# A change to a kernel

A Trainium2 kernel in raw Bass. Each change is traced through the code before it is run; then its result is given, and at the end why.

## The inputs

From the reference program:

~~~python
kernel_name = 'mk_sandwich_d4_jaxref_r4_fef1c5'
~~~

The reference program's inputs, by name, type and shape:

~~~text
L0_attn_x: float32 [8, 512, 256]
L0_attn_norm1_w: float32 [256]
L0_attn_norm2_w: float32 [256]
L0_attn_conv_w: float32 [256, 4]
L0_attn_conv_b: float32 [256]
L0_attn_wq: float32 [256, 256]
L0_attn_wk: float32 [256, 256]
L0_attn_wv: float32 [256, 256]
L0_attn_wb: float32 [256, 16]
L0_attn_wa: float32 [256, 16]
L0_attn_wo: float32 [256, 256]
L0_attn_wg: float32 [256, 691]
L0_attn_wu: float32 [256, 691]
L0_attn_wd: float32 [691, 256]
L0_ffn_router_w: float32 [256, 16]
L0_ffn_wg_r: float32 [16, 256, 64]
L0_ffn_wu_r: float32 [16, 256, 64]
L0_ffn_wd_r: float32 [16, 64, 256]
L0_ffn_wg_s: float32 [2, 256, 128]
L0_ffn_wu_s: float32 [2, 256, 128]
L0_ffn_wd_s: float32 [2, 128, 256]
L1_attn_fw_in_w: float32 [1024, 256]
L1_attn_fw_conv_w: float32 [512, 1, 4]
L1_attn_fw_conv_b: float32 [512]
L1_attn_fw_xproj_w: float32 [48, 512]
L1_attn_fw_dt_w: float32 [512, 16]
L1_attn_fw_dt_b: float32 [512]
L1_attn_fw_Alog: float32 [512, 16]
L1_attn_fw_Dp: float32 [512]
L1_attn_fw_out_w: float32 [256, 512]
L1_attn_bw_in_w: float32 [1024, 256]
L1_attn_bw_conv_w: float32 [512, 1, 4]
L1_attn_bw_conv_b: float32 [512]
L1_attn_bw_xproj_w: float32 [48, 512]
L1_attn_bw_dt_w: float32 [512, 16]
L1_attn_bw_dt_b: float32 [512]
L1_attn_bw_Alog: float32 [512, 16]
L1_attn_bw_Dp: float32 [512]
L1_attn_bw_out_w: float32 [256, 512]
L1_attn_proj_w: float32 [256, 512]
L1_attn_proj_b: float32 [256]
L1_attn_ln_w: float32 [256]
L1_attn_ln_b: float32 [256]
L1_ffn_router_w: float32 [8, 256]
L1_ffn_w1: float32 [8, 512, 256]
L1_ffn_w2: float32 [8, 256, 512]
L2_attn_W_hash: float32 [256, 16]
L2_attn_W_q: float32 [256, 256]
L2_attn_b_q: float32 [256]
L2_attn_W_v: float32 [256, 256]
L2_attn_b_v: float32 [256]
L2_attn_W_o: float32 [256, 256]
L2_attn_b_o: float32 [256]
L2_ffn_CB: float32 [256, 256]
L2_ffn_SCB: float32 [256]
L2_ffn_bias: float32 [256]
L3_attn_w_attn: float32 [256, 768]
L3_attn_w_proj: float32 [256, 256]
L3_attn_decay_raw: float32 [16]
L3_ffn_w_freq_real: float32 [256, 256]
L3_ffn_w_freq_imag: float32 [256, 256]
L3_ffn_bias: float32 [256]
~~~

## The kernel

This version passes the check below. Parts that the changes do not touch are left out, as marked.

~~~python
from contextlib import ExitStack
import numpy as np
import concourse.bass as bass
from concourse import mybir
F32 = mybir.dt.float32
BF16 = mybir.dt.bfloat16
I32 = mybir.dt.int32
U32 = mybir.dt.uint32
ALU = mybir.AluOpType
ACT = mybir.ActivationFunctionType
AX = mybir.AxisListType
P = 128
BATCH, SEQ, DIM = 8, 512, 256
TPB = SEQ // P
NT = BATCH * TPB
KC = DIM // P
# ... lines 17 to 27 left out
    def link(self, ins):
        self.mark(ins)
        self.wait()
# ... lines 31 to 52 left out
        sb = lambda name, shape, dt=F32: ctx.enter_context(nc.sbuf_tensor(name, shape, dt))
        self.X = sb("X", [P, NT, DIM])
        self.ident = sb("ident", [P, P])
# ... lines 56 to 69 left out
    chain.mark(dve.scalar_tensor_tensor(out=y, in0=t, scalar=1.5, in1=y, op0=ALU.subtract, op1=ALU.mult))
# ... lines 71 to 78 left out
def norm_stage(dve, chain, core, tiles, stage, eps=LN_EPS):
# ... lines 80 to 101 left out
        last = dve.tensor_scalar(xn[:, j, :], tiles[j], core.mv[:, j, 0:1], core.rs[:, 0, j:j + 1], ALU.subtract, ALU.mult)
# ... lines 103 to 106 left out
def back_stage(dve, chain, core, b, y, stage, y_read=None):
# ... lines 108 to 112 left out
        last = dve.tensor_scalar(core.tmp[:, j, :], y[:, j, :], core.mv[:, j, 0:1], core.rs[:, 0, j:j + 1],
                                 ALU.subtract, ALU.mult)
# ... lines 115 to 122 left out
def back(dve, chain, core, b, y, y_read=None):
# ... lines 124 to 134 left out
    core.first_loaded, core.x_loaded = (ctx.enter_context(nc.semaphore(n)) for n in ("first_loaded", "x_loaded"))
# ... lines 136 to 152 left out
def epilogue(core, out_dram, rows=range(BATCH)):
# ... lines 154 to 160 left out
def delta_project(core, qkv, gates, conv_w_dram, conv_b_dram, norm_w_dram, w_dram):
    nc = core.nc
    name = "proj"
    K = conv_w_dram.shape[1]
    HEADS, HD = 16, 16
    QK = 2 * DIM
    with ExitStack() as ctx:
        sb = lambda n, shape, dt=F32: ctx.enter_context(nc.sbuf_tensor(f"{name}_{n}", shape, dt))
        ps = lambda n, shape: ctx.enter_context(nc.psum_tensor(f"{name}_{n}", shape, F32))
        sem = Signals(nc, ctx, name)
        xn = sb("xn", [P, TPB, DIM])
        xs = sb("xs", [P, KC, K - 1 + SEQ])
        conv = sb("conv", [P, KC, SEQ])
        xc = sb("xc", [P, KC, SEQ])
        cw, cb, nw = sb("cw", [P, KC, K]), sb("cb", [P, KC]), sb("nw", [P, KC])
# ... lines 176 to 182 left out
        loaded, consts = sem("loaded"), sem("consts")
        xn_ready, turned, xs_ready, conv_ready, xc_ready = (sem(n) for n in ("xn_ready", "turned", "xs_ready", "conv_ready", "xc_ready"))
# ... lines 185 to 259 left out
        def _(dve):
# ... lines 261 to 275 left out
            def convolve(b):
                dve.wait_ge(xs_ready, b + 1)
                wait_from(dve, xc_ready, b)
                for k in range(KC):
                    chain.mark(dve.tensor_scalar(conv[:, k, :], xs[:, k, K - 1:], cw[:, k, K - 1:K], cb[:, k:k + 1], ALU.mult, ALU.add))
                chain.wait()
                for tap in range(K - 1):
                    for k in range(KC):
                        ins = dve.scalar_tensor_tensor(out=conv[:, k, :], in0=xs[:, k, tap:tap + SEQ], scalar=cw[:, k, tap:tap + 1],
                                                       in1=conv[:, k, :], op0=ALU.mult, op1=ALU.add)
                        if tap == K - 2:
                            ins.then_inc(conv_ready, 1)
                        else:
                            chain.mark(ins)
                    if tap < K - 2:
                        chain.wait()
            def lengths(b):
# ... lines 293 to 296 left out
                for c in range(2):
                    part = qkv[:, :, c * HD:(c + 1) * HD, bass.ds(HEADS * b, HEADS)]
                    scale = norm[:, 0, :].rearrange("p (j c h) -> p j c h", j=TPB, c=2)[:, :, c, :]
# ... lines 300 to 324 left out
def delta_recurrence(core, qkv, gates):
    nc = core.nc
    name = "scan"
    HEADS, HD = 16, 16
    SPANS = SEQ // P
    GROUPS = 3 * HD // 4
    G = 4
    TURNS = P // G
    HALF = HD // 2
    with ExitStack() as ctx:
        sb = lambda n, shape, dt=F32: ctx.enter_context(nc.sbuf_tensor(f"{name}_{n}", shape, dt))
        ps = lambda n, shape: ctx.enter_context(nc.psum_tensor(f"{name}_{n}", shape, F32))
# ... lines 337 to 352 left out
        def _(pe):
            for s in range(SPANS):
                for g in range(PER):
                    n = PER * s + g
                    wait_from(pe, taken, n - 3)
                    for i in range(4):
                        if g < GROUPS:
                            src = qkv[:, s, g * 4 + i, :]
                        elif i < 2:
                            src = gates[:, s, i, :]
# ... lines 363 to 373 left out
        def _(act):
            for s in range(SPANS):
                wait_from(act, states_used, TURNS * s)
                for g in range(PER):
                    n = PER * s + g
                    act.wait_ge(sent, n + 1)
                    if g < GROUPS:
                        part, at = (1, 0, 2)[g // 4], g % 4 * 4
# ... lines 382 to 417 left out
        def _(dve):
            chain = Chain(dve, chain_dve)
            chain.mark(dve.memset(states[:, 2 * G - 1, :, :], 0.0))
            def span(s):
# ... lines 422 to 428 left out
                for t in range(P):
# ... lines 430 to 453 left out
                    for i, half in enumerate(halves):
                        after(5 + i)
                        ins = dve.scalar_tensor_tensor(out=states[:, now, half, :], in0=states[:, old, half, :],
# ... lines 457 to 465 left out
def delta_finish(core, o, wo_dram, norm_w_dram, wg_dram, wu_dram, wd_dram):
# ... lines 467 to 469 left out
    HEADS, HD = 16, 16
    I = wg_dram.shape[1]
    NB = -(-I // P)
    sizes = [min(P, I - P * m) for m in range(NB)]
    with ExitStack() as ctx:
        sb = lambda n, shape, dt=F32: ctx.enter_context(nc.sbuf_tensor(f"{name}_{n}", shape, dt))
        ps = lambda n, shape: ctx.enter_context(nc.psum_tensor(f"{name}_{n}", shape, F32))
        sem = Signals(nc, ctx, name)
        xn = sb("xn", [P, TPB, DIM])
# ... lines 479 to 483 left out
        act_g, mid = sb("act_g", [P, 2, SEQ]), sb("mid", [P, 2, SEQ])
# ... lines 485 to 489 left out
        py = ps("py", [P, TPB, DIM])
        loaded = sem("loaded")
        os_ready, o_sent, oT_ready, mix_ready, hn_ready, hn_sent, hnT_ready = (
            sem(n) for n in ("os_ready", "o_sent", "oT_ready", "mix_ready", "hn_ready", "hn_sent", "hnT_ready"))
        gu_ready, silu_ready, mid_ready, y_ready, y_read, chain_dve = (
# ... lines 495 to 505 left out
        LOADS = 16 * (4 + NB)
# ... lines 507 to 516 left out
        def _(pe):
# ... lines 518 to 531 left out
            def row(b, p, first=False, last=False, more=True):
                def up(m):
# ... lines 534 to 536 left out
                    for i, w in enumerate((wg, wu)):
                        for k in range(KC):
                            done = pe.matmul(pgu[0:sizes[m], m % 2, i, :], w[:, k, m * P:m * P + sizes[m]], hnT[:, p, k, :],
                                             start=k == 0, stop=k == KC - 1)
                    done.then_inc(gu_ready, 1)
                def down(m):
# ... lines 543 to 545 left out
                    for j in range(TPB):
                        done = pe.matmul(py[:, j, :], mid[0:sizes[m], m % 2, j * P:(j + 1) * P], wd[0:sizes[m], m, :],
# ... lines 548 to 591 left out
        def _(dve):
# ... lines 593 to 600 left out
            def normalise(b, p, part):
                own = h[:, p]
# ... lines 603 to 619 left out
                else:
# ... lines 621 to 623 left out
                    for j in range(TPB):
                        ins = dve.tensor_scalar(hn[:, j, :], own[:, j, :], rs[:, 0, j:j + 1], None, ALU.mult)
# ... lines 626 to 647 left out
def delta_layer(core, conv_w, conv_b, norm1_w, norm2_w, wqkvba, wo, wg, wu, wd):
    nc = core.nc
    with ExitStack() as ctx:
        qkv = ctx.enter_context(nc.sbuf_tensor("qkv", [P, TPB, 48, P], F32))
        gates = ctx.enter_context(nc.sbuf_tensor("gates", [P, TPB, 2, P], F32))
# ... lines 653 to 655 left out
def wait_from(eng, sem, value):
    if not isinstance(value, int) or value > 0:
        eng.wait_ge(sem, value)
def fused_moe_layer(core, router_dram, wg_dram, wu_dram, wd_dram, spread_dram):
    nc = core.nc
    E = router_dram.shape[1]
    NB = wg_dram.shape[1] // P
# ... lines 663 to 665 left out
    with ExitStack() as ctx:
        sb = lambda n, shape, dt=F32: ctx.enter_context(nc.sbuf_tensor(f"{name}_{n}", shape, dt))
        ps = lambda n, shape: ctx.enter_context(nc.psum_tensor(f"{name}_{n}", shape, F32))
        sem = Signals(nc, ctx, name)
        xn = sb("xn", [P, TPB, DIM])
        xT = sb("xT", [P, 2, KC, SEQ])
# ... lines 672 to 679 left out
        at = sb("at", [P, TPB, 8], U32)
# ... lines 681 to 690 left out
        py = ps("py", [P, TPB, DIM])
        router_loaded, loaded, consts = sem("router_loaded"), sem("loaded"), sem("consts")
        xn_ready, turned, xT_ready = sem("xn_ready"), sem("turned"), sem("xT_ready")
# ... lines 694 to 696 left out
        y_ready, y_read, chain_dve = sem("y_ready"), sem("y_read"), sem("chain_dve")
# ... lines 698 to 713 left out
        def _(pe):
# ... lines 715 to 735 left out
            def row(b, p, first=False, last=False, more=True):
# ... lines 737 to 747 left out
                def down(m):
# ... lines 749 to 751 left out
                    for j in range(TPB):
                        done = pe.matmul(py[:, j, :], hT[:, m % 2, j * P:(j + 1) * P], wd[:, m, :],
# ... lines 754 to 863 left out
def row_stats(dve, chain, core, first, end, ready):
    own = slice(first, end)
# ... lines 866 to 872 left out
    chain.mark(dve.tensor_scalar(v, core.row_mv[:, own, 1], LN_EPS, None, ALU.add))
    rsqrt(dve, chain, y, v, half, t)
    dve.sem_inc(ready, 1)
def finish_stage(dve, chain, core, b, y, rows, stage):
    tiles = [y[:, j, :] for j in range(TPB)]
    wide = lambda i: rows[:, i, :].unsqueeze(1).broadcast_to([P, TPB, DIM])
    chain.wait()
    if stage == 0:
        chain.mark(dve.tensor_tensor(y, y, wide(0), ALU.add))
    elif stage % NORM_STAGES:
        norm_stage(dve, chain, core, tiles, stage % NORM_STAGES - 1)
    else:
# ... lines 885 to 887 left out
        if stage == NORM_STAGES:
            chain.link(dve.tensor_tensor(y, y, wide(1), ALU.mult))
            chain.mark(dve.tensor_tensor(y, y, wide(2), ALU.add))
        else:
            xb = core.X[:, bass.ds(TPB * b, TPB), :]
            chain.mark(dve.tensor_tensor(xb, xb, y, ALU.add))
FINISH_STAGES = 2 * NORM_STAGES + 1
def finish(dve, chain, core, b, y, rows, stages=range(FINISH_STAGES)):
    for stage in stages:
        finish_stage(dve, chain, core, b, y, rows, stage)
def mamba_direction(core, name, flipped, c_dram, part_dram, w, proj_dram, post=None):
    nc = core.nc
    CI = w["Alog"].shape[0] // P
    N = w["Alog"].shape[1]
    R = w["dt_w"].shape[0]
    K = w["conv_w"].shape[1]
    XD = w["xproj_w"].shape[1]
    Q = 2
    NQ = N // Q
    STEPS = NQ * CI
    REUSE = 4
# ... lines 909 to 919 stand in the diff
        ps = lambda n, shape: ctx.enter_context(nc.psum_tensor(f"{name}_{n}", shape, F32))
        sem = Signals(nc, ctx, name)
        in_w, xproj_w, dt_w = sb("in_w", [P, KC, 2 * CI * P]), sb("xproj_w", [P, CI, XD]), sb("dt_w", [R, CI * P])
        out_w, proj = sb("out_w", [P, CI, DIM]), sb("proj", [P, KC, DIM])
# ... lines 924 to 929 stand in the diff
        parts = sb("parts", [P, 2, SEQ], BF16)
        e = sb("e", [P, CI, SEQ])
        rest = e[:, 0, :]
        delta, du = sb("delta", [P, 2, CI, SEQ]), sb("du", [P, 2, CI, SEQ])
# ... lines 934 to 940 stand in the diff
        if post:
            rows = sb("rows", [P, 3, DIM])
        B = ps("B", [P, 2, Q, SEQ])
# ... lines 944 to 956 stand in the diff
        LOADS, LATE_LOADS = 16 * 6, 16 * (4 + (3 if post else 0))
        def time(ap):
            return ap[:, ::-1] if flipped else ap
        def chunk_read_at(s):
            return [c for c in range(CI) if (NQ * (c + 1) - 1 + Y_LAG) % STEPS == s]
        def row_of_chunk(b, c):
            return b if NQ * (c + 1) - 1 + Y_LAG < STEPS else b - 1
        @block.sync
        def _(sp):
            for dst, src in ((alog, w["Alog"]), (in_w, w["in_w"]), (cw, w["conv_w"])):
                sp.dma_start(dst[:, :, :], src.rearrange("(k p) n -> p k n", p=P)).then_inc(loaded, 16)
            with nc.allow_non_contiguous_dma(reason="short vectors"):
                for i, n in enumerate(("conv_b", "dt_b", "Dp")):
                    sp.dma_start(vec[:, i, :], w[n].rearrange("(k p) -> p k", p=P)).then_inc(loaded, 16)
            for dst, src in ((xproj_w, w["xproj_w"]), (out_w, w["out_w"]), (proj, proj_dram)):
                sp.dma_start(dst[:, :, :], src.rearrange("(k p) n -> p k n", p=P)).then_inc(late_loaded, 16)
            sp.dma_start(dt_w[:, :], w["dt_w"]).then_inc(late_loaded, 16)
            if post:
                for i, v in enumerate(post):
                    sp.dma_start(rows[:, i, :], row_of(v).broadcast_to([P, DIM])).then_inc(late_loaded, 16)
            def store_c(b):
                sp.wait_ge(xd_copied, b + 1)
                sp.dma_start(c_dram[b % 2], xd[R:R + N, :]).then_inc(c_stored, 16)
            def row(b):
                sp.wait_ge(c_stored, 16 * (b + 1))
                for s in range(STEPS):
                    q = s % NQ
                    wait_from(sp, hc_ready, STEPS * b + s - RING + 1)
                    sp.dma_start(Cs[:, s % RING, :, :], c_dram[b % 2, Q * q:Q * q + Q, :].rearrange("(a n) t -> a (n t)", a=1)
                                 .broadcast_to([P, Q * SEQ])).then_inc(c_loaded[s % RING], 16)
# ... lines 987 to 1001 left out
            if post:
                sp.wait_ge(log_ready, BATCH)
                sp.dma_start(early, part_dram[:, 0:TPB, :]).then_inc(early_fetched, 16)
            sp.wait_ge(scanned, STEPS * BATCH)
# ... lines 1006 to 1010 left out
        def _(pe):
            def spread_b(b, p, s):
                if s == 0:
                    pe.wait_ge(low_ready, b + 1)
                wait_from(pe, scanned, STEPS * b + s - 1)
                for i in range(Q):
                    last = pe.matmul(B[:, s % 2, i, :], pick[:, Q * (s % NQ) + i, :], parts[:, p, :], start=True, stop=True)
                last.then_inc(b_sent, 1)
            def add_up(b, s):
                c, q = s // NQ, s % NQ
# ... lines 1021 to 1028 stand in the diff
                wait_from(pe, z_read, CI * b)
                transposes(pe, core, xn, pw, turned)
            def inner(b, p, c):
# ... lines 1032 to 1038 stand in the diff
            def gate(b, p, c):
                bank = 1 - c % 2
                if c < 2:
                    pe.wait_ge(dt_read, CI * (b + 1))
                    wait_from(pe, proj_read, 2 * (b - 2) + c + 1)
                else:
                    pe.wait_ge(z_read, CI * b + c - 1)
                for k in range(KC):
                    last = pe.matmul(pw[:, bank, :], in_w[:, k, (CI + c) * P:(CI + c + 1) * P], xT[:, p, k, :], start=k == 0, stop=k == KC - 1)
                last.then_inc(z_ready, 1)
            def xproj(b, p, half):
                pe.wait_ge(u_ready, b + 1)
                if half == 0:
                    wait_from(pe, cat_ready, KC * (b - 2) + 1)
                for c in range(CI // 2 * half, CI // 2 * (half + 1)):
                    last = pe.matmul(pw[0:XD, 0, :], xproj_w[:, c, :], u[:, p, c, :], start=c == 0, stop=c == CI - 1)
                if half == 1:
                    last.then_inc(xd_ready, 1)
            def dt(b, c):
                if c == 0:
                    pe.wait_ge(xd_copied, b + 1)
                    wait_from(pe, cat_ready, KC * (b - 1))
                elif c == 1:
                    pe.wait_ge(xd_read, b + 1)
                else:
                    pe.wait_ge(dt_read, CI * b + c - 1)
                pe.matmul(pw[:, 1 - c % 2, :], dt_w[:, c * P:(c + 1) * P], xd[0:R, :], start=True, stop=True).then_inc(dt_ready, 1)
# ... lines 1066 to 1080 stand in the diff
                bank = 1 - half
                pe.wait_ge(cat_ready, KC * (b + 1))
                if not last:
                    pe.wait_ge(dt_read, CI * (b + 2) + 3 + half)
                for j in (2 * half, 2 * half + 1):
                    for k in range(KC):
                        done = pe.matmul(pw[:, bank, j % 2 * DIM:(j % 2 + 1) * DIM], cat[:, k, j * P:(j + 1) * P], proj[:, k, :],
                                         start=k == 0, stop=k == KC - 1)
                done.then_inc(proj_ready, 1)
            def head(b, p, s):
                if s == PE_AT["turn"]:
                    turn_input(b)
                if s in PE_AT["xi"]:
                    inner(b, p, PE_AT["xi"].index(s))
                if s in PE_AT["xd"]:
                    xproj(b, p, PE_AT["xd"].index(s))
                for c in range(CI):
                    if s == PE_AT["dt"][c]:
                        dt(b, c)
                if s in PE_AT["z"]:
                    gate(b, p, PE_AT["z"].index(s))
            def tail(b, s, last=False):
                if s in PE_AT["out"]:
                    project_out(b, PE_AT["out"].index(s), last)
                if s in PE_AT["proj"]:
                    project(b, PE_AT["proj"].index(s), last)
            def row(b, p, first=False, last=False, more=True):
                for s in range(STEPS):
                    if s + 1 < STEPS:
                        spread_b(b, p, s + 1)
                    elif not last:
# ... lines 1112 to 1114 left out
                    elif not first:
                        add_up(b - 1, s - LAG + STEPS)
                    if not last:
                        head(b + 1, 1 - p, s)
                    if not first:
                        tail(b - 1, s, last)
            for s in range(STEPS):
                if s == PE_AT["xi"][0]:
                    pe.wait_ge(loaded, LOADS)
# ... lines 1124 to 1130 stand in the diff
                add_up(BATCH - 1, s)
            for s in range(STEPS):
                tail(BATCH - 1, s, True)
        @block.scalar
        def _(act):
            chain = Chain(act, chain_act)
            act.wait_ge(loaded, LOADS)
            chain.link(act.activation(A[:, :, :], alog[:, :, :], ACT.Exp))
            chain.link(act.activation(A[:, :, :], A[:, :, :], ACT.Copy, scale=-1.0))
            act.wait_ge(consts, 2)
            chain.restart()
            def decay(b, p, s):
                c, q = s // NQ, s % NQ
                if s == 0:
                    act.wait_ge(delta_ready, b + 1)
                wait_from(act, scanned, STEPS * b + s - RING + 1)
                for i in range(Q):
                    done = act.activation(dA[:, s % RING, i, 1:], delta[:, p, c, 1:], ACT.Exp, scale=A[:, c, Q * q + i:Q * q + i + 1])
                done.then_inc(dA_ready, 1)
            def head(b, p, s):
                if s == ACT_AT["xT"]:
                    act.wait_ge(turned, b + 1)
                    wait_from(act, x_ready, b - 1)
                    for k in range(KC):
                        last = act.activation(time(xT[:, p, k, :]), pw[:, k, :], ACT.Copy)
                    last.then_inc(xT_ready, 1)
                if s in ACT_AT["tap"]:
# ... lines 1158 to 1165 stand in the diff
                if s == ACT_AT["xd"]:
                    act.wait_ge(xd_ready, b + 1)
                    wait_from(act, c_stored, 16 * b)
                    wait_from(act, low_ready, b)
                    act.activation(xd[:, :], pw[0:XD, 0, :], ACT.Copy).then_inc(xd_copied, 1)
                    act.activation(parts[0:XD, p, :], pw[0:XD, 0, :], ACT.Copy).then_inc(xd_read, 1)
                if s == ACT_AT["mid"]:
                    act.wait_ge(high_less, b + 1)
                    act.activation(parts[64:XD, p, :], rest[64:XD, :], ACT.Copy).then_inc(mid_ready, 1)
                for c in range(CI):
                    if s == ACT_AT["dt"][c]:
                        act.wait_ge(dt_ready, CI * b + c + 1)
                        wait_from(act, g_ready, STEPS * (b - 1))
                        act.activation(du[:, p, c, :], pw[:, 1 - c % 2, :], ACT.Identity, bias=vec[:, 1, c:c + 1]).then_inc(dt_read, 1)
                if s == ACT_AT["abs"]:
                    act.wait_ge(dt_read, CI * b + CI)
                    act.wait_ge(low_ready, b + 1)
                    chain.mark(act.activation(e[:, :, :], du[:, p, :, :], ACT.Abs))
                if s == ACT_AT["exp"]:
                    chain.wait()
                    chain.mark(act.activation(e[:, :, :], e[:, :, :], ACT.Exp, scale=-1.0))
                if s == ACT_AT["w"]:
                    chain.wait()
                    act.activation(delta[:, p, :, :], e[:, :, :], ACT.Identity, bias=1.0).then_inc(w_ready, 1)
                if s == ACT_AT["ln"]:
                    act.wait_ge(rest_ready, b + 1)
                    act.activation(delta[:, p, :, :], delta[:, p, :, :], ACT.Ln).then_inc(ln_ready, 1)
# ... lines 1193 to 1199 stand in the diff
                    act.activation(sz[:, p, :, :], sz[:, p, :, :], ACT.Silu).then_inc(sz_ready, 1)
            def tail(b, p, last_row=False):
                if not last_row:
                    act.wait_ge(turned, b + 3)
                wait_from(act, proj_ready, 2 * b)
                for k in range(KC):
                    last = act.activation(cat[:, k, :], time(xT[:, p, k, :]), ACT.Copy)
                last.then_inc(x_ready, 1)
            def row(b, p, first=False, last=False, more=True):
                for s in range(STEPS):
                    if s + AHEAD < STEPS:
                        decay(b, p, s + AHEAD)
                    elif not last:
                        decay(b + 1, 1 - p, s + AHEAD - STEPS)
                    if s == ACT_AT["xT"] and not first:
                        tail(b - 1, 1 - p, last)
                    if not last:
                        head(b + 1, 1 - p, s)
                chain.restart()
            for s in range(STEPS):
                head(0, 0, s)
            chain.restart()
            for s in range(AHEAD):
                decay(0, 0, s)
            rows_in_order(row)
# ... lines 1225 to 1230 stand in the diff
                wait_from(pool, proj_ready, 2 * (b - 2))
                for j in range(TPB):
                    t = TPB * b + j
                    last = pool.tensor_scalar(xn[:, j, :], core.X[:, t, :], core.row_mv[:, t, 0:1], core.row_rs[:, 0, t:t + 1],
                                              ALU.subtract, ALU.mult)
                last.then_inc(xn_ready, 1)
            def split(b, p, s):
                pool.wait_ge(xd_read, b + 1)
                wait_from(pool, log_ready, b)
                pool.wait_ge(consts, 3)
                wait_from(pool, hc_ready, STEPS * (b - 1) + s + 1)
                pool.tensor_tensor(rest[64:XD, :], xd[64:XD, :], parts[64:XD, p, :], ALU.subtract).then_inc(high_less, 1)
                pool.wait_ge(high_less, b + 1)
            def split_low(b, p, s):
                pool.wait_ge(mid_ready, b + 1)
                wait_from(pool, hc_ready, STEPS * (b - 1) + s + 1)
                pool.tensor_tensor(parts[96:XD, p, :], rest[96:XD, :], parts[96:XD, p, :], ALU.subtract).then_inc(low_ready, 1)
                pool.wait_ge(low_ready, b + 1)
            def log1p(b, p):
                pool.wait_ge(ln_ready, b + 1)
                pool.tensor_tensor(delta[:, p, :, :], delta[:, p, :, :], e[:, :, :], ALU.subtract).then_inc(log_ready, 1)
            def drive(b, p, c):
                pool.wait_ge(delta_ready, b + 1)
# ... lines 1254 to 1259 stand in the diff
                    split_low(b, p, s)
                if s == POOL_AT["log"]:
# ... lines 1262 to 1282 stand in the diff
                        normalise(b + 2)
            normalise(0)
            pool.memset(dA[:, :, :, 0:1], 0.0).then_inc(consts, 1)
            pool.memset(parts[:, :, :], 0.0).then_inc(consts, 1)
            spread = lambda at: core.ident_bf[:, at:at + N].unsqueeze(2).broadcast_to([P, N, P])
# ... lines 1288 to 1317 stand in the diff
                                             op0=ALU.subtract, op1=ALU.subtract).then_inc(rest_ready, 1)
                if s == DVE_AT["delta"]:
                    dve.wait_ge(log_ready, b + 1)
                    dve.scalar_tensor_tensor(out=delta[:, p, :, :], in0=du[:, p, :, :], scalar=0.0, in1=delta[:, p, :, :],
                                             op0=ALU.max, op1=ALU.add).then_inc(delta_ready, 1)
# ... lines 1323 to 1331 stand in the diff
                    dve.wait_ge(out_ready, KC * b + k + 1)
                    dve.wait_ge(x_ready, b + 1)
                    dve.tensor_tensor(time(cat[:, k, :]), pw[:, k, :], time(cat[:, k, :]), ALU.add).then_inc(cat_ready, 1)
                if s in DVE_AT["end"]:
                    half = DVE_AT["end"].index(s)
                    dve.wait_ge(proj_ready, 2 * b + half + 1)
                    pp = pw[:, 1 - half, :].rearrange("p (j n) -> p j n", n=DIM)
                    own = y[:, 2 * half:2 * half + 2, :]
                    if not post:
                        wait_from(dve, stored, 16 * b)
                        dve.tensor_copy(own, pp).then_inc(proj_read, 1)
                    else:
                        dve.wait_ge(fetched, 16 * b + 16)
                        dve.tensor_tensor(own, pp, own, ALU.add).then_inc(proj_read, 1)
            def drive(b, p, s):
                c, q = s // NQ, s % NQ
                if q == 0:
                    dve.wait_ge(du_ready, CI * b + c + 1)
                dve.wait_ge(b_sent, STEPS * b + s + 1)
                dve.tensor_tensor(B[:, s % 2, :, :], B[:, s % 2, :, :], du[:, p, c, :].unsqueeze(1).broadcast_to([P, Q, SEQ]),
                                  ALU.mult).then_inc(g_ready, 1)
            def scan(b, s):
                dve.wait_ge(dA_ready, STEPS * b + s + 1)
                wait_from(dve, summed, STEPS * b + s - REUSE + 1)
                dve.wait_ge(g_ready, STEPS * b + s + 1)
                flat = lambda t: t.rearrange("p n t -> p (n t)")
                dve.tensor_tensor_scan(flat(G[:, s % REUSE, :, :]), flat(dA[:, s % RING, :, :]), flat(B[:, s % 2, :, :]), 0.0, ALU.mult, ALU.add
                                       ).then_inc(scanned, 1)
            def row(b, p, first=False, last=False, more=True):
                for s in range(STEPS):
                    drive(b, p, s)
                    for c in chunk_read_at(s):
                        of = row_of_chunk(1, c)
                        if of == 1:
# ... lines 1366 to 1395 left out
    row(0, 0, first=True)
# ... lines 1397 to 1410 left out
def expert_mlp_layer(core, router_dram, w1_dram, w2_dram, part_dram, post):
# ... lines 1412 to 1417 left out
    with ExitStack() as ctx:
        sb = lambda n, shape, dt=F32: ctx.enter_context(nc.sbuf_tensor(f"{name}_{n}", shape, dt))
        ps = lambda n, shape: ctx.enter_context(nc.psum_tensor(f"{name}_{n}", shape, F32))
        sem = Signals(nc, ctx, name)
        xn = sb("xn", [P, TPB, DIM])
        xT = sb("xT", [P, 2, KC, SEQ])
# ... lines 1424 to 1428 left out
        at = sb("at", [P, TPB, 8], U32)
# ... lines 1430 to 1440 left out
        py = ps("py", [P, 2, TPB, DIM])
        loaded, consts = sem("loaded"), sem("consts")
        w_loaded = [sem(f"w_loaded{e}") for e in range(2)]
        xn_ready, turned, xT_ready = sem("xn_ready"), sem("turned"), sem("xT_ready")
        logits_ready, gap_ready, exps_ready = sem("logits_ready"), sem("gap_ready"), sem("exps_ready")
        up_ready, h_ready, y_ready, y_read, chain_dve = sem("up_ready"), sem("h_ready"), sem("y_ready"), sem("y_read"), sem("chain_dve")
# ... lines 1447 to 1467 left out
        def _(pe):
# ... lines 1469 to 1480 left out
            def row(b, p, first=False, last=False, more=True):
                def up(e):
                    for c in range(HC):
                        n = UP * b + HC * e + c
                        wait_from(pe, h_ready, n - 1)
                        for k in range(KC):
                            done = pe.matmul(ph[:, c % 2, :], w1[:, e, k, c * P:(c + 1) * P], xT[:, p, k, :],
                                             start=k == 0, stop=k == KC - 1)
                        done.then_inc(up_ready, 1)
                def down(e):
                    pe.wait_ge(h_ready, UP * b + HC * (e + 1))
                    wait_from(pe, y_read, E * b + e - 1)
                    for j in range(TPB):
                        for c in range(HC):
                            done = pe.matmul(py[:, e % 2, j, :], hT[:, e % 2, c, j * P:(j + 1) * P], w2[:, e, c, :],
# ... lines 1496 to 1536 left out
        def _(dve):
# ... lines 1538 to 1564 left out
            def row(b, p, first=False, last=False, more=True):
                for e in range(E):
                    dve.wait_ge(y_ready, E * b + e + 1)
                    for j in range(TPB):
                        g = gate[:, p, j, e:e + 1]
                        if e == 0:
                            ins = dve.tensor_scalar(acc[:, j, :], py[:, 0, j, :], g, None, ALU.mult)
                        else:
                            ins = dve.scalar_tensor_tensor(out=acc[:, j, :], in0=py[:, e % 2, j, :], scalar=g, in1=acc[:, j, :],
# ... lines 1574 to 1597 left out
def bucket_attention_layer(core, hash_dram, wq_dram, bq_dram, wv_dram, bv_dram, wo_dram, bo_dram, limits_dram, pick_dram):
    nc = core.nc
    name = "lsh"
    HEADS, HD = 8, 32
    SPAN = P // HEADS
# ... lines 1603 to 1605 left out
    QUADS, GROUPS = 4, 2
    BLOCKS, RING, COUNTS = UNITS // QUADS, 3, 8
# ... lines 1608 to 1621 left out
    def rounds_of(first=False, last=False, more=True, tail=False):
        gone = ("y",) * first + ("q", "v") * (last or tail) + ("x", "hash", "angle") * (tail or not more)
        done = (("sum", 1), ("spread", 1)) * first + (("sum", 0), ("spread", 0)) * tail
# ... lines 1625 to 1632 left out
    def rounds_in(slot, b, p, first, last, more, tail):
# ... lines 1634 to 1640 left out
        own = (-1, 1 - p) if part else (0, p)
# ... lines 1642 to 1653 left out
    with ExitStack() as ctx:
        sb = lambda n, shape, dt=F32: ctx.enter_context(nc.sbuf_tensor(f"{name}_{n}", shape, dt))
        ps = lambda n, shape: ctx.enter_context(nc.psum_tensor(f"{name}_{n}", shape, F32))
# ... lines 1657 to 1660 left out
        xn, xT = sb("xn", [P, TPB, DIM]), sb("xT", [P, 2, KC, SEQ])
        q = sb("q", [P, KC, SEQ])
        rest = sb("rest", [P, SEQ])
        parts = sb("parts", [P, 3, KC, SEQ], BF16)
# ... lines 1665 to 1671 left out
        before = sb("before", [P, COUNTS, SEQ], BF16)
# ... lines 1673 to 1694 left out
        parts_dram = nc.dram_tensor("lsh_query_parts", (3, HEADS, HD, SEQ), BF16, kind="Internal").ap()
        LOADS = 16 * 9
# ... lines 1697 to 1700 left out
        def _(sp):
# ... lines 1702 to 1715 left out
            def stacked(b, half):
                done = s.late_loaded if half else s.early_loaded
# ... lines 1718 to 1746 left out
        def _(pool):
# ... lines 1748 to 1754 left out
            def tie(b, block):
                at = block % 2 * QUADS
# ... lines 1757 to 1784 left out
        def _(pe):
            def long_step(kind, part, p, step):
                if kind == "q":
                    return pe.matmul(spare[:, :], wq[:, step, part * P:(part + 1) * P], xT[:, p, step, :], start=step == 0, stop=step == 1)
                at = (2 * part + step) * P
# ... lines 1790 to 1830 left out
            def count(b, block):
# ... lines 1832 to 1836 left out
                for h, j, at in heads:
                    own = slice(h // 2 * 2 * SPAN, (h // 2 + 1) * 2 * SPAN)
                    pe.matmul(ranks[own, :], mine[:, h, own], before[:, at, :], start=block == 0, stop=False, skip_group_check=True)
                for h, j, at in heads:
                    own = slice(h // 2 * 2 * SPAN, (h // 2 + 1) * 2 * SPAN)
# ... lines 1842 to 1844 left out
            def scores(b, p, n):
# ... lines 1846 to 1853 left out
                own = slice(i * P, (i + 1) * P)
# ... lines 1855 to 1857 left out
            def turn(b, n):
# ... lines 1859 to 1876 left out
            def row(b, p, first=False, last=False, more=True, tail=False):
                for n in range(UNITS if not tail else SLOTS_IN_TAIL):
# ... lines 1879 to 1881 left out
                    if (n >= 3 or not first) and not (tail and n >= 3):
                        at, _, item = old(3)
# ... lines 1884 to 1887 left out
                    if (n >= 8 or not first) and not (tail and n >= 8):
                        ob, op, at = old(8)
# ... lines 1890 to 2038 left out
def decay_attention_layer(core, wqk_dram, wv_dram, wo_dram, decay_dram, log_dist_dram, pick_dram):
    nc = core.nc
    name = "causal"
    HEADS, HD, ROOM = 16, 16, 32
    GROUPS, QUADS = 2, P // ROOM
    PER_GROUP = HEADS // GROUPS
    SIDES = ((0, 0, 1, 1, 0, 2, 1, 2), (0, 1, 0, 1, 2, 0, 2, 1))
    QKC = 2 * DIM // P
    BIG, LARGEST = 1e30, 3e38
    UNITS = HEADS * TPB
    BLOCKS = UNITS // QUADS
    RING = 3
# ... lines 2051 to 2055 left out
    with ExitStack() as ctx:
        sb = lambda n, shape, dt=F32: ctx.enter_context(nc.sbuf_tensor(f"{name}_{n}", shape, dt))
        ps = lambda n, shape: ctx.enter_context(nc.psum_tensor(f"{name}_{n}", shape, F32))
# ... lines 2059 to 2063 left out
        after = sb("after", [P, P])
        xn, xT = sb("xn", [P, TPB, DIM]), sb("xT", [P, KC, SEQ])
        rest = sb("rest", [P, 2, SEQ])
        parts = sb("parts", [P, 3, QKC, SEQ], BF16)
# ... lines 2068 to 2084 left out
        parts_dram = nc.dram_tensor("qk_parts", (3, 2 * HEADS, HD, SEQ), BF16, kind="Internal").ap()
        LOADS = 16 * 6
# ... lines 2087 to 2385 left out
def linear_layer(core, name, w_dram, scale_dram, bias_dram, dft=None, out_dram=None):
    nc = core.nc
    with ExitStack() as ctx:
        sb = lambda n, shape, dt=F32: ctx.enter_context(nc.sbuf_tensor(f"{name}_{n}", shape, dt))
        sem = Signals(nc, ctx, name)
        xn = sb("xn", [P, TPB, DIM])
        xT = sb("xT", [P, KC, SEQ])
        w = sb("w", [P, KC, DIM])
        bias = sb("bias", [P, DIM])
        scale = sb("scale", [P, DIM])
# ... lines 2396 to 2400 left out
        pt = ctx.enter_context(nc.psum_tensor(f"{name}_pt", [P, KC, SEQ], F32))
        py = ctx.enter_context(nc.psum_tensor(f"{name}_py", [P, TPB, DIM], F32))
        loaded, w_ready, w_acc = sem("loaded"), sem("w_ready"), sem("w_acc")
        xn_ready, turned, xT_ready, y_ready, y_read = (sem(n) for n in ("xn_ready", "turned", "xT_ready", "y_ready", "y_read"))
# ... lines 2405 to 2501 left out
        core = Core(nc, ctx)
# ... lines 2503 to 2534 left out
    turn = 2 * np.pi * (np.outer(n, n) % DIM) / DIM
# ... lines 2536 to 2585 left out
~~~

## The check

Each version is built for the chip and then run in the instruction-level simulator with its race detector on. The run must end, and the outputs must be finite and agree with the reference within bounds. A version can fail by a data race, a semaphore race, a deadlock, NaN or inf, wrong values, a read of memory that it has not written, or a refusal by the build. The simulator fills memory that was never written with NaN and refuses most reads of bytes that still belong to an earlier tile.

## Change 1, to the kernel above

~~~diff
--- before.py
+++ after.py
@@ -909,11 +909,11 @@
     RING = 4
     AHEAD = 2
     LAG = 2
-    PE_AT = {'turn': 0, 'xi': (1, 2, 4, 5), 'out': (6, 7, 8, 9), 'xd': (10, 11), 'dt': (13, 13, 15, 15), 'proj': (17, 18), 'z': (21, 22, 24, 25)}
-    ACT_AT = {'xT': 1, 'tap': (2, 3, 5, 6), 'silu': 8, 'xd': 12, 'mid': 14, 'dt': (14, 14, 16, 16), 'abs': 17, 'exp': 18, 'w': 19, 'ln': 21,
-              'z': (22, 23, 25, 26), 'silu_z': 28}
-    DVE_AT = {'conv': (3, 4, 6, 7), 'cat': (9, 11), 'end': (19, 20), 'rest': 20, 'delta': 23}
-    POOL_AT = {'parts': 13, 'low': 15, 'xn': 20, 'log': 21, 'du': (24, 25, 26, 27)}
+    PE_AT = {'turn': 0, 'xi': (1, 2, 5, 7), 'out': (7, 8, 10, 11), 'xd': (16, 17), 'dt': (19, 19, 20, 20), 'proj': (21, 22), 'z': (24, 25, 27, 28)}
+    ACT_AT = {'xT': 1, 'tap': (2, 4, 6, 9), 'silu': 15, 'xd': 18, 'mid': 20, 'dt': (20, 20, 21, 21), 'abs': 22, 'exp': 22, 'w': 23, 'ln': 25,
+              'z': (25, 26, 28, 29), 'silu_z': 30}
+    DVE_AT = {'cat': (10, 13), 'end': (23, 24), 'rest': 24, 'delta': 27}
+    POOL_AT = {'conv': 3, 'parts': 19, 'low': 21, 'xn': 23, 'log': 26, 'du': (28, 29, 30, 31)}
     Y_LAG = LAG + 1
     with ExitStack() as ctx:
         sb = lambda n, shape, dt=F32: ctx.enter_context(nc.sbuf_tensor(f"{name}_{n}", shape, dt))
@@ -924,6 +924,7 @@
         cw, vec = sb("cw", [P, CI, K]), sb("vec", [P, 3, CI])
         alog, A = sb("alog", [P, CI, N]), sb("A", [P, CI, N])
         pick = sb("pick", [P, N, P], BF16)
+        skip = sb("skip", [P, CI, P])
         xn, xT = sb("xn", [P, TPB, DIM]), sb("xT", [P, 2, KC, SEQ])
         u, sz = sb("u", [P, 2, CI, SEQ]), sb("sz", [P, 2, CI, SEQ])
         xd = sb("xd", [XD, SEQ])
@@ -934,7 +935,6 @@
         Cs = sb("Cs", [P, RING, Q, SEQ])
         dA = sb("dA", [P, RING, Q, SEQ])
         G = sb("G", [P, REUSE, Q, SEQ])
-        yz = sb("yz", [P, CI, SEQ])
         cat = xn.rearrange("p (k j) n -> p k (j n)", k=KC)
         y = core.tmp
         early = e[:, 0:2, :].rearrange("p a (j n) -> p (a j) n", n=DIM)
@@ -944,13 +944,13 @@
         py = ps("py", [P, 2, SEQ])
         pw = ps("pw", [P, 2, SEQ])
         loaded, late_loaded, consts = sem("loaded"), sem("late_loaded"), sem("consts")
-        names = ("pick_half xn_ready turned xT_ready x_ready xi_ready tap_ready conv_ready u_ready z_ready z_read sz_ready xd_ready xd_copied xd_read "
+        names = ("pick_half conv_part xn_ready turned xT_ready x_ready xi_ready tap_ready conv_ready u_ready z_ready z_read sz_ready xd_ready xd_copied xd_read "
                  "dt_ready dt_read w_ready rest_ready ln_ready log_ready delta_ready du_ready c_stored high_less mid_ready low_ready "
-                 "b_sent dA_ready g_ready scanned hc_ready summed y_ready yz_ready "
+                 "b_sent dA_ready g_ready scanned hc_ready summed y_ready "
                  "out_ready cat_ready proj_ready proj_read stored fetched early_fetched stats_ready chain_dve chain_act").split()
-        (pick_half, xn_ready, turned, xT_ready, x_ready, xi_ready, tap_ready, conv_ready, u_ready, z_ready, z_read, sz_ready, xd_ready, xd_copied, xd_read,
+        (pick_half, conv_part, xn_ready, turned, xT_ready, x_ready, xi_ready, tap_ready, conv_ready, u_ready, z_ready, z_read, sz_ready, xd_ready, xd_copied, xd_read,
          dt_ready, dt_read, w_ready, rest_ready, ln_ready, log_ready, delta_ready, du_ready, c_stored, high_less, mid_ready, low_ready,
-         b_sent, dA_ready, g_ready, scanned, hc_ready, summed, y_ready, yz_ready,
+         b_sent, dA_ready, g_ready, scanned, hc_ready, summed, y_ready,
          out_ready, cat_ready, proj_ready, proj_read, stored, fetched, early_fetched, stats_ready, chain_dve, chain_act) = (sem(n) for n in names)
         c_loaded = [sem(f"c_loaded{i}") for i in range(RING)]
         block = sem.block()
@@ -1021,8 +1021,9 @@
                 pe.wait_ge(hc_ready, STEPS * b + s + 1)
                 if q == 0:
                     wait_from(pe, y_ready, CI * b + c - 1)
+                    pe.matmul(py[:, c % 2, :], skip[:, c, :], u[:, b % 2, c, :], start=True, stop=False)
                 for i in range(Q):
-                    done = pe.matmul(py[:, c % 2, :], core.ident[:, :], G[:, s % REUSE, i, :], start=q == 0 and i == 0, stop=q == NQ - 1 and i == Q - 1)
+                    done = pe.matmul(py[:, c % 2, :], core.ident[:, :], G[:, s % REUSE, i, :], start=False, stop=q == NQ - 1 and i == Q - 1)
                 done.then_inc(summed, 1)
             def turn_input(b):
                 pe.wait_ge(xn_ready, b + 1)
@@ -1032,7 +1033,7 @@
                 if c < 2:
                     pe.wait_ge(xT_ready, b + 1)
                 else:
-                    pe.wait_ge(conv_ready, CI * b + c - 1)
+                    pe.wait_ge(tap_ready, CI * b + c - 1)
                 for k in range(KC):
                     last = pe.matmul(pw[:, c % 2, :], in_w[:, k, c * P:(c + 1) * P], xT[:, p, k, :], start=k == 0, stop=k == KC - 1)
                 last.then_inc(xi_ready, 1)
@@ -1066,15 +1067,15 @@
             def project_out(b, at, last):
                 m, half = at // 2, at % 2
                 if at == 0:
-                    pe.wait_ge(yz_ready, CI * (b + 1))
+                    pe.wait_ge(y_ready, CI * (b + 1))
                 if half == 0:
                     if not last:
-                        pe.wait_ge(conv_ready, CI * (b + 2) + 3 + m)
+                        pe.wait_ge(tap_ready, CI * (b + 2) + 3 + m)
                     else:
                         pe.wait_ge(z_read, CI * BATCH)
                         wait_from(pe, proj_read, 2 * b)
                 for c in range(CI // 2 * half, CI // 2 * (half + 1)):
-                    done = pe.matmul(pw[:, m, :], out_w[:, c, m * P:(m + 1) * P], yz[:, c, :], start=c == 0, stop=c == CI - 1)
+                    done = pe.matmul(pw[:, m, :], out_w[:, c, m * P:(m + 1) * P], sz[:, b % 2, c, :], start=c == 0, stop=c == CI - 1)
                 if half == 1:
                     done.then_inc(out_ready, 1)
             def project(b, half, last):
@@ -1124,7 +1125,7 @@
                 if s == PE_AT["xd"][0]:
                     pe.wait_ge(late_loaded, LATE_LOADS)
                 head(0, 0, s)
-            pe.wait_ge(consts, 3)
+            pe.wait_ge(consts, 3 + CI)
             spread_b(0, 0, 0)
             rows_in_order(row)
             for s in range(STEPS - LAG, STEPS):
@@ -1158,8 +1159,13 @@
                     c = ACT_AT["tap"].index(s)
                     act.wait_ge(xi_ready, CI * b + c + 1)
                     wait_from(act, y_ready, CI * (b - 1))
-                    act.activation(u[:, p, c, :], pw[:, c % 2, :], ACT.Identity, bias=vec[:, 0, c:c + 1], scale=cw[:, c, K - 1:K]
-                                   ).then_inc(tap_ready, 1)
+                    taps = (e[:, :, :], delta[:, p, :, :])[c % 2]
+                    wait_from(act, log_ready, b)
+                    wait_from(act, conv_ready, CI * b + c - 1)
+                    act.activation(u[:, p, c, :], pw[:, c % 2, :], ACT.Identity, bias=vec[:, 0, c:c + 1], scale=cw[:, c, K - 1:K])
+                    for back_by in range(1, K):
+                        last = act.activation(taps[:, back_by - 1, :], pw[:, c % 2, :], ACT.Copy, scale=cw[:, c, K - 1 - back_by:K - back_by])
+                    last.then_inc(tap_ready, 1)
                 if s == ACT_AT["silu"]:
                     act.wait_ge(conv_ready, CI * b + CI)
                     act.activation(u[:, p, :, :], u[:, p, :, :], ACT.Silu).then_inc(u_ready, 1)
@@ -1193,7 +1199,7 @@
                 if s in ACT_AT["z"]:
                     c = ACT_AT["z"].index(s)
                     act.wait_ge(z_ready, CI * b + c + 1)
-                    wait_from(act, yz_ready, CI * (b - 1))
+                    wait_from(act, out_ready, KC * (b - 1))
                     act.activation(sz[:, p, c, :], pw[:, 1 - c % 2, :], ACT.Copy).then_inc(z_read, 1)
                 if s == ACT_AT["silu_z"]:
                     act.wait_ge(z_read, CI * b + CI)
@@ -1225,6 +1231,16 @@
             tail(BATCH - 1, (BATCH - 1) % 2, True)
         @block.gpsimd
         def _(pool):
+            def convolve(b, p, at):
+                c, back_by = at // (K - 1), at % (K - 1) + 1
+                taps = (e[:, :, :], delta[:, p, :, :])[c % 2]
+                own = u[:, p, c, back_by:]
+                if back_by == 1:
+                    pool.wait_ge(tap_ready, CI * b + c + 1)
+                else:
+                    pool.wait_ge(conv_part, (K - 2) * (CI * b + c) + back_by - 1)
+                pool.tensor_tensor(own, own, taps[:, back_by - 1, 0:SEQ - back_by], ALU.add
+                                   ).then_inc(conv_ready if back_by == K - 1 else conv_part, 1)
             def normalise(b):
                 pool.wait_ge(stats_ready, 1 if b == 0 else 2)
                 wait_from(pool, turned, b)
@@ -1254,6 +1270,8 @@
                 pool.wait_ge(u_ready, b + 1)
                 pool.tensor_tensor(du[:, p, c, :], delta[:, p, c, :], u[:, p, c, :], ALU.mult).then_inc(du_ready, 1)
             def head(b, p, s):
+                if 0 <= s - POOL_AT["conv"] < CI * (K - 1):
+                    convolve(b, p, s - POOL_AT["conv"])
                 if s == POOL_AT["parts"]:
                     split(b, p, s)
                 if s == POOL_AT["low"]:
@@ -1262,21 +1280,11 @@
                     log1p(b, p)
                 if s in POOL_AT["du"]:
                     drive(b, p, POOL_AT["du"].index(s))
-            def gated(b, p, c):
-                pool.wait_ge(sz_ready, b + 1)
-                pool.wait_ge(y_ready, CI * b + c + 1)
-                pool.tensor_tensor(yz[:, c, :], yz[:, c, :], sz[:, p, c, :], ALU.mult).then_inc(yz_ready, 1)
             def row(b, p, first=False, last=False, more=True):
                 for s in range(STEPS):
                     pool.wait_ge(scanned, STEPS * b + s + 1)
                     pool.wait_ge(c_loaded[s % RING], 16 * (STEPS // RING) * b + 16 * (s // RING + 1))
                     pool.tensor_tensor(G[:, s % REUSE, :, :], G[:, s % REUSE, :, :], Cs[:, s % RING, :, :], ALU.mult).then_inc(hc_ready, 1)
-                    for c in chunk_read_at(s):
-                        of = row_of_chunk(1, c)
-                        if of == 1:
-                            gated(b, p, c)
-                        elif not first:
-                            gated(b - 1, 1 - p, c)
                     if not last:
                         head(b + 1, 1 - p, s)
                     if s == POOL_AT["xn"] and more:
@@ -1288,30 +1296,17 @@
             pool.tensor_tensor(pick[:, :, :], spread(32), spread(64), ALU.add).then_inc(pick_half, 1)
             pool.wait_ge(pick_half, 1)
             pool.tensor_tensor(pick[:, :, :], pick[:, :, :], spread(96), ALU.add).then_inc(consts, 1)
+            pool.wait_ge(loaded, LOADS)
+            for c in range(CI):
+                pool.tensor_tensor(skip[:, c, :], core.ident[:, :], vec[:, 2, c:c + 1].broadcast_to([P, P]), ALU.mult).then_inc(consts, 1)
             for s in range(STEPS):
                 head(0, 0, s)
             normalise(1)
             rows_in_order(row)
-            for c in range(CI):
-                if row_of_chunk(BATCH, c) < BATCH:
-                    gated(BATCH - 1, (BATCH - 1) % 2, c)
         @block.vector
         def _(dve):
             chain = Chain(dve, chain_dve)
-            def convolve(b, p, c):
-                dve.wait_ge(tap_ready, CI * b + c + 1)
-                src, dst = pw[:, c % 2, :], u[:, p, c, :]
-                for back_by in range(1, K):
-                    ins = dve.scalar_tensor_tensor(out=dst[:, back_by:], in0=src[:, 0:SEQ - back_by],
-                                                   scalar=cw[:, c, K - 1 - back_by:K - back_by], in1=dst[:, back_by:],
-                                                   op0=ALU.mult, op1=ALU.add)
-                    if back_by < K - 1:
-                        chain.link(ins)
-                    else:
-                        ins.then_inc(conv_ready, 1)
             def head(b, p, s):
-                if s in DVE_AT["conv"]:
-                    convolve(b, p, DVE_AT["conv"].index(s))
                 if s == DVE_AT["rest"]:
                     dve.wait_ge(w_ready, b + 1)
                     dve.scalar_tensor_tensor(out=e[:, :, :], in0=delta[:, p, :, :], scalar=1.0, in1=e[:, :, :],
@@ -1323,9 +1318,8 @@
             def read_sum(b, p, c):
                 dve.wait_ge(summed, STEPS * b + NQ * (c + 1))
                 if c == 0:
-                    wait_from(dve, out_ready, KC * b)
-                dve.scalar_tensor_tensor(out=yz[:, c, :], in0=u[:, p, c, :], scalar=vec[:, 2, c:c + 1], in1=py[:, c % 2, :],
-                                         op0=ALU.mult, op1=ALU.add).then_inc(y_ready, 1)
+                    dve.wait_ge(sz_ready, b + 1)
+                dve.tensor_tensor(sz[:, p, c, :], py[:, c % 2, :], sz[:, p, c, :], ALU.mult).then_inc(y_ready, 1)
             def tail(b, s):
                 if s in DVE_AT["cat"]:
                     k = DVE_AT["cat"].index(s)
~~~

### Trace

**1. Diff, hunk by hunk.**
- Step tables: PE, ACT, DVE and Pool slots move; `conv` goes to `POOL_AT`, starting at 3.
- SBUF: `skip` [P,CI,P] added, `yz` [P,CI,SEQ] removed.
- Semaphores: `conv_part` added, `yz_ready` removed.
- `add_up`: a `skip` x `u` matmul opens `py[:, c % 2]`; identity matmuls take start=False.
- `inner`, `project_out`: wait on `tap_ready` for `pw`; `project_out` reads `sz`, after `y_ready`.
- PE setup: `consts` 3 + CI.
- ACT tap: writes `u` and three scaled copies into `e` or `delta`. ACT z: waits `out_ready`.
- Pool: `convolve` added, `gated` removed, `skip` built.
- DVE: `convolve` removed; `read_sum` multiplies `py` by `sz` in place.

**2. Numbers.** The layout gives CI = 4, K = 4, N = 16, NQ = 8, STEPS = 32, RING = REUSE = 4. The `range(1, K)` taps are 3, matching `e[:, 0..2]`; `e` and `delta[:, p]` have four rows. SBUF gains 2 KiB and loses 8 KiB.

**3. Convolution arithmetic.** Old: `dst[back_by:] += src[0:SEQ-back_by] * cw[K-1-back_by]`. New: ACT stores `pw * cw[K-1-back_by]` in `taps[back_by-1]`; Pool adds `taps[:, back_by-1, 0:SEQ-back_by]` to `u[back_by:]`. At c = 0, back_by = 1, 2, 3 use cw columns 2, 1, 0. These are the same products. Pool touches only SBUF here, with two inputs, which is legal for it.

**4. Pool counts.** `conv_part` rises twice per chunk. At b=0,c=0: back_by 2 waits 1, back_by 3 waits 2. At b=1,c=2: n=6, waits 13 and 14, after 12 from earlier chunks. At b=7,c=3 the waits are 63 and 64 of 64. `conv_ready` rises once per chunk, so Silu's CI*b+4 is exact. Each add waits for the previous one, and chunk starts wait `tap_ready`, on the last of four ACT instructions. ACT is strict FIFO, so that increment covers the `u` write too.

**5. Can a tap overwrite `e` or `delta` still in use?** `e` was last read by `log1p` of row b-1; `wait_from(act, log_ready, b)` covers it. Inside a row c=2 reuses `e` after `conv_ready` CI*b+1 (chunk 0), and c=3 reuses `delta` after CI*b+2 (chunk 1). `delta[:, p]` belonged to row b-2: its decays on ACT precede `y_ready` CI*(b-1) through `dA_ready` and the scan, and its Pool `du` reads precede it through `du_ready`, the drive and the scan. Later writers: `split` writes `rest` after `xd_read`, which follows `u_ready` and so all of `conv_ready`; abs and w come later still. `early` overlays `e` only after `log_ready` BATCH. No unordered pair appears.

**6. `pw` banks.** xi2 overwrites bank 0 after `tap_ready` CI*b+1, when ACT has finished all four reads; xi3 does so after CI*b+2. `project_out(b-1)` m=0 waits `tap_ready` CI*(b+1)+3, the third chunk of head row b+1, the last bank 0 user; m=1 waits for the fourth. PE's order over the banks (turn, xi, out, xd, dt, proj, z) is the old one. Bank 0 for xproj waits cat k=0; dt0 on bank 1 waits cat k=1; both waits remain.

**7. `py` and the skip term.** The skip matmul gives `diag(D).T @ u`, D*u per partition. It has start=True after `y_ready` CI*b+c-1, when chunk c-2 has left that bank. It covers all 512 columns, so later start=False matmuls accumulate. `u[:, b%2]` was complete for PE through `u_ready` in `xproj(b)`. Its next writer, the tap of row b+2, waits `y_ready` CI*(b+1), after `summed`. `skip` reads `vec` behind `pool.wait_ge(loaded, LOADS)`; PE waits for 7 `consts` increments, 2 memsets + pick + 4.

**8. `sz`.** ACT writes z, silu raises `sz_ready`; DVE waits b+1 at c=0 and multiplies in place, with one PSUM and one SBUF input, which is legal. PE reads after `y_ready` CI*(b+1). Row b's z write waits `out_ready` KC*(b-1), meaning rows through b-2, the same p. The value is (sum + D*u)*silu(z), as before. The removed DVE wait on `out_ready` guarded only `yz`.

**9. Deadlock among the new slots?** ACT step s first issues decay s+2, needing scans through s-2. Pool step s needs scan s. PE step s issues spread s+1.
- Pool 3 needs ACT 2, which needs PE 1 (xi0) and DVE 2 (last y of the previous row), fed by PE 1.
- ACT 6 (tap 2) needs PE 5 and Pool 5. Pool 5 needs scan 5, whose decay came at ACT 3.
- ACT 9 needs PE 7 and Pool 8; scan 8 takes its decay from ACT 6 and its B from PE 7.
- Pool 12 needs ACT 9; ACT 15 needs Pool 14; PE 16 needs ACT 15.
- PE 7 out needs ACT 6, PE 10 needs ACT 9; DVE 10 and 13 follow PE 8 and 11.

**10. Second half of the row.** ACT 18 needs PE 17, Pool 19 needs ACT 18, ACT 20 mid needs Pool 19, Pool 21 needs ACT 20, ACT 22 needs Pool 21. PE 20 needs ACT 20's dt0/dt1, fed by PE 19; PE 21/22 need ACT 21. Abs and exp share step 22, and `chain.wait()` separates them. DVE 24 needs ACT 23; ACT 25 needs DVE 24; Pool 26 needs ACT 25; DVE 27 needs Pool 26. That last one is tight: Pool 26 needs scan 26. The placement of `scan` inside DVE's row is left out; a scan within its own step satisfies it. PE 24/25 need DVE 23/24, fed by PE 21/22. ACT 30's decay of the next row needs DVE 27. No backward edge is printed. SP's `store_c` position is also left out.

**11. Indexing.** `u[:, b % 2, ...]` and `sz[:, b % 2, ...]` on PE need b to support `%`; whether `rows_in_order` passes an integer is not printed. `c_dram[b % 2]` uses the form on SP, which does not settle PE. The value equals p, since row 0 has p=0 and p alternates.

**12. Tails.** The last PE tail waits `y_ready` 32, and Pool's removed final `gated` has no printed waiter. `Copy` with a [P,1] scale fits ScalarE's affine with pointer operands.

**13. Weighing.** No certain fault was found. The riskiest new access is the tap copies over `e` and `delta`, closed by `wait_from(act, y_ready, CI * (b - 1))`, `wait_from(act, log_ready, b)` and `wait_from(act, conv_ready, CI * b + c - 1)`. Remaining risk is the unseen DVE scan placement at steps 26/27, and `b % 2`. The forecast is a pass.

Verdict before the run: it passes the check (chance of passing: 80 in 100).

### Result

The version passed the check. It also gave the right result on a Trainium2 chip.

## Why change 1 passed

A near version deadlocked:

~~~text
DeadlockException: Deadlock detected!
simulate(): machine quiescent with 49 timeline(s) still parked — deadlock:
  core 0 I-11339: parked on SemWait { wait: SyncWait { sync_type: semaphore, id: 175, ant_name: Some("fw_xd_copied"), wait_mode: sem_ge_imm, wait_value: Some(1), wait_reg: None }, receive_overhead_ns: 0 }
  core 0 I-11917: parked on SemWait { wait: SyncWait { sync_type: semaphore, id: 175, ant_name: Some("fw_xd_copied"), wait_mode: sem_ge_imm, wait_value: Some(1), wait_reg: None }, receive_overhead_ns: 29 }
[cut]
~~~

From that version to this one:

~~~diff
--- before.py
+++ after.py
@@ -910,9 +910,9 @@
     AHEAD = 2
     LAG = 2
-    PE_AT = {'turn': 0, 'xi': (1, 2, 5, 7), 'out': (7, 8, 10, 11), 'xd': (16, 16), 'dt': (18, 18, 19, 19), 'proj': (21, 22), 'z': (24, 25, 27, 28)}
-    ACT_AT = {'xT': 1, 'tap': (2, 4, 6, 9), 'silu': 15, 'xd': 17, 'mid': 19, 'dt': (19, 19, 20, 20), 'abs': 21, 'exp': 21, 'w': 22, 'ln': 24,
+    PE_AT = {'turn': 0, 'xi': (1, 2, 5, 7), 'out': (7, 8, 10, 11), 'xd': (16, 17), 'dt': (19, 19, 20, 20), 'proj': (21, 22), 'z': (24, 25, 27, 28)}
+    ACT_AT = {'xT': 1, 'tap': (2, 4, 6, 9), 'silu': 15, 'xd': 18, 'mid': 20, 'dt': (20, 20, 21, 21), 'abs': 22, 'exp': 22, 'w': 23, 'ln': 25,
               'z': (25, 26, 28, 29), 'silu_z': 30}
-    DVE_AT = {'cat': (10, 13), 'end': (23, 24), 'rest': 23, 'delta': 26}
-    POOL_AT = {'conv': 3, 'parts': 18, 'low': 20, 'xn': 23, 'log': 25, 'du': (27, 28, 29, 30)}
+    DVE_AT = {'cat': (10, 13), 'end': (23, 24), 'rest': 24, 'delta': 27}
+    POOL_AT = {'conv': 3, 'parts': 19, 'low': 21, 'xn': 23, 'log': 26, 'du': (28, 29, 30, 31)}
     Y_LAG = LAG + 1
     with ExitStack() as ctx:
~~~

The easiest place to break is the lookup of slots by value. `xproj` is issued by `if s in PE_AT["xd"]:` with `PE_AT["xd"].index(s)`. That gives one call per step, and `index` returns the first match. Only half 1 reaches `last.then_inc(xd_ready, 1)`. The passing table has `'xd': (16, 17)`: step 16 gives half 0, step 17 gives half 1, so ACT at 18 gets its `xd_ready`.

The near version has `'xd': (16, 16)`. Step 16 issues half 0 and no step issues half 1. `xd_ready` is never raised, so `act.wait_ge(xd_ready, b + 1)` blocks and `xd_copied` stays 0. The message shows two waits parked on `fw_xd_copied` for value 1; `store_c(0)` and `dt(0, 0)` are the printed waits of that form, likely the pair.

Repeats in `dt` are harmless, because `for c in range(CI)` compares each entry. The other tables read through `index` have distinct entries. The rule comes from the code; the message fits it. The near version's other slot shifts were not run separately.

The borrowed tap buffers hold too: `wait_from(act, y_ready, CI * (b - 1))` covers row b-2's `delta[:, p]`, `wait_from(act, log_ready, b)` covers the previous row's `e`, and `wait_from(act, conv_ready, CI * b + c - 1)` covers reuse inside a row.

The trace in hindsight. The forecast was right. Steps 4 to 8 decided it: the `conv_part` counts (13 and 14, then 63 and 64), the 7 `consts` increments and the bank waits recount correctly. The gap is in step 10: "ACT 18 needs PE 17" takes for granted that PE 17 issues half 1, without testing the tuple against `index(s)`, which is where the near version failed. Step 10 also rested on left-out lines for the scan's place and for `store_c`, and step 11 for `b % 2`. The pass settles that these build, and the simulator and chip runs both end correctly.

To carry over. When a change edits a step table, check how each entry is looked up: under `if s in T` with `T.index(s)`, a repeated step drops the later call and any increment it carries, while a loop that compares every entry allows repeats.
